# A change to a kernel

A Trainium2 kernel in raw Bass. Each change is traced through the code before it is run; then its result is given, and at the end why.

## The inputs

The reference program's inputs, by name, type and shape:

~~~text
L0_attn_a_x: float32 [4, 512, 256]
L0_attn_a_log_decay: float32 [16]
L0_attn_a_Wq: float32 [256, 256]
L0_attn_a_Wk: float32 [256, 256]
L0_attn_a_Wv: float32 [256, 256]
L0_attn_a_Wo: float32 [256, 256]
L0_attn_a_Wg1: float32 [256, 16]
L0_attn_a_Wg2: float32 [16, 256]
L0_attn_a_norm_w: float32 [256]
L0_attn_b_Wq: float32 [256, 256]
L0_attn_b_Wk: float32 [256, 64]
L0_attn_b_Wv: float32 [256, 64]
L0_attn_b_Wout: float32 [256, 256]
L0_ffn_gate_weight: float32 [32, 256]
L0_ffn_gate_up_proj: float32 [32, 192, 256]
L0_ffn_down_proj: float32 [32, 256, 96]
~~~

## The kernel

This version passes the check below. Parts that the changes do not touch are left out, as marked.

~~~python
from contextlib import ExitStack, contextmanager
import concourse.bass as bass
import numpy as np
from concourse import mybir
F32 = mybir.dt.float32
F32R = mybir.dt.float32r
I32 = mybir.dt.int32
U32 = mybir.dt.uint32
ALU = mybir.AluOpType
ACT = mybir.ActivationFunctionType
AX = mybir.AxisListType
P = 128
B, N, D = 4, 512, 256
TT = N // P
NT = B * TT
KD = D // P
H, HD = 16, 16
KV = 4
G = H // KV
# ... lines 20 to 24 left out
QKV = D + 2 * KV * HD
# ... lines 26 to 40 left out
AREA = 4 * TT * H * HD + TT * QKV + 3 * 4 * TT * KV * HD
# ... lines 42 to 45 left out
    def sem(name):
        given.append(nc.alloc_semaphore(name))
        return given[-1]
# ... lines 49 to 51 left out
class Area:
    def __init__(self, nc, ctx, name, columns):
        ctx.enter_context(nc.sbuf_tensor(name, [P, columns], F32))
        self.nc, self.name, self.end = nc, name, nc.sbuf_base
        self.start = self.end - 4 * columns
class Placer:
    def __init__(self, area, use, at=None):
        self.area, self.use, self.at = area, use, area.start if at is None else at
    def take(self, name, shape, dt):
        size = int(np.prod(shape[1:])) * 4
        v = self.area.nc.alloc_sbuf_tensor_at(f"{self.use}_{name}", shape, dt, offset=self.at)
        self.at += (size + 31) // 32 * 32
        assert self.at <= self.area.end
# ... lines 65 to 70 left out
    def __init__(self, eng, sem, base=0):
        self.eng, self.sem, self.base, self.n = eng, sem, base, 0
# ... lines 73 to 82 left out
def product(nc, out, stationary, moving, start, stop):
    pairs = [(s, m, sp, mp) for s, m in zip(stationary, moving) for sp, mp in PASSES]
    for i, (s, m, sp, mp) in enumerate(pairs):
        last = nc.tensor.matmul(out, s.hi if sp == "hi" else s.lo, m.hi if mp == "hi" else m.lo,
                                start=start and i == 0, stop=stop and i == len(pairs) - 1,
                                skip_group_check=True)
    return last
def lightning(nc, X, ident, ps, d, area, routing, xs_dram, tables_loaded, first_loads, x_loaded, load_down):
    HH = H // KD
    QUADS = H // 4
    UNITS = QUADS * TT
    HT2 = TT // 2
    W = HT2 * P
    STEPS_AHEAD = UNITS // 2
    DRAIN = 11
    FINAL = 2 * QUADS + 2
    BY_ACT = 36
    SPREAD = ((0, 1), (2,), (4,), (5,), (6,), (7,), (8,), (9, 11), (10,), (12,), (13, 14), (15,), (16,))
    SPREAD_LAST = ((0, 1), (2,), (4,), (5,), (6,), (7,), (8,), (), (), (9, 11), (10,), (), (12,), (13,))
# ... lines 102 to 104 left out
    with ExitStack() as ctx:
        signal = ctx.enter_context(signals(nc))
        def sb(n, shape, dt=F32):
            return ctx.enter_context(nc.sbuf_tensor(f"a_{n}", shape, dt))
        def sem(n):
            return signal(f"a_{n}")
# ... lines 111 to 115 left out
        w_qkv_hi = until_projected.take("w_qkv", [P, KD, 3 * D], F32R)
        split_at = until_projected.at
        w_qkv = Parts(w_qkv_hi, until_projected.take("w_qkv_lo", [P, KD, 3 * D], F32R))
        w_qkv_raw = Placer(area, "a_raw", split_at).take("w_qkv", [P, KD, 3 * D], F32)
# ... lines 120 to 123 left out
        ld_heads = sb("ld_heads", [P, H])
# ... lines 125 to 131 left out
        decay = sb("decay", [P, H, P])
        q_decay = sb("q_decay", [P, KD, P])
        k_decay = sb("k_decay", [P, H])
        k_left = sb("k_left", [P, H])
        chunk_decay = sb("chunk_decay", [P, KD])
        xn = sb("xn", [P, HT2, D])
# ... lines 138 to 148 stand in the diff
        state = sb("state", [P, 2, KD, HH * PAD])
        outer = sb("outer", [P, KD, HH * PAD])
        o_t = sb("o_t", [P, 2, N])
        og = sb("og", [P, 2, D])
        sq = sb("sq", [P, D])
        ss = sb("ss", [P, H])
        ms = sb("ms", [P, H])
        root = sb("root", [P, H])
        rrms = sb("rrms", [P, H])
        og_norm = sb("og_norm", [P, D])
        og_t = parts("og_t", [P, KD, P])
        norm = Norm(nc, sb, signal, "a_ln", xn, HT2)
        vec = sem("vec")
        early_loaded, const_loaded, late_loaded = sem("early_loaded"), sem("const_loaded"), sem("late_loaded")
        w_hi_done, w_lo_done = sem("w_hi_done"), sem("w_lo_done")
# ... lines 164 to 173 stand in the diff
        o_ready, o_sb, o_turned, og_ready = sem("o_ready"), sem("o_sb"), sem("o_turned"), sem("og_ready")
        sq_ready, ss_ready, ms_ready, rrms_ready = sem("sq_ready"), sem("ss_ready"), sem("ms_ready"), sem("rrms_ready")
        scaled, normed = sem("scaled"), sem("normed")
        og_turned, og_hi, og_lo = sem("og_turned"), sem("og_hi"), sem("og_lo")
        y_ready, y_added = sem("y_ready"), sem("y_added")
# ... lines 179 to 181 left out
        early = [(w_qkv, w_qkv_raw, d["Wqkv"]), (w_g1, w_g1_raw, d["Wg1"])]
# ... lines 183 to 187 left out
        def some(count):
            return not isinstance(count, int) or count > 0
        def exists(chunk):
            return not isinstance(chunk, int) or 0 <= chunk < NT
        def first(b):
            return isinstance(b, int) and b == 0
# ... lines 194 to 198 left out
        def steps_at(unit):
            for f in range(B - 1):
                at, table = unit - (f + 1) * UNITS - FINAL, SPREAD_LAST if f == B - 2 else SPREAD
                if 0 <= at < len(table):
                    for step in table[at]:
# ... lines 204 to 217 left out
        def scatters_at(unit):
            for k in range(sent_until(unit), sent_until(unit + 1)):
                yield k // routing.ALL, k % routing.ALL
            at = 2 * (unit - B * UNITS - 2 * QUADS)
            if 0 <= at < IN_DRAIN:
                yield B - 2, at
                yield B - 2, at + 1
        def next_half(u, b):
            nth = u // STEPS_AHEAD + 1
            return 2 * b + nth, nth % 2
        def front_of(s, g):
# ... lines 229 to 234 stand in the diff
            return X[:, bass.ds(b * TT + h * HT2, HT2), :]
        def split_loaded(eng, loads, loaded):
            eng.wait_ge(loaded, 16 * len(loads))
            for w, raw, _ in loads:
# ... lines 239 to 245 left out
        def _(sp):
            first_loads(sp, 0)
            sp.dma_start(ident[:, :], d["ident"]).then_inc(ident_loaded, 16)
# ... lines 249 to 255 left out
            sp.wait_ge(kv_sb, NT)
            load_down(sp)
        @block.tensor
        def _(pe):
            def project(s, g):
                x = [xt[:, k, :] for k in range(KD)]
                front, alone = front_of(s, g), isinstance(g, int) and g == 0
# ... lines 263 to 268 stand in the diff
                    if s == 2:
                        norm.wait_low(pe, g, KD - 1)
                        pe.wait_ge(w_lo_done, len(early))
                    elif not alone:
                        pe.wait_ge(q_sb, g + 1)
                    for m in range(KD):
                        o = (s - 2) * D + m * P
                        ins = product(nc, front[:, m * W:(m + 1) * W], [w_qkv[:, k, o:o + P] for k in range(KD)],
                                      x, True, True)
                    ins.then_inc(q_ready if s == 2 else k_ready, 1)
                if s == 4:
                    if not alone:
                        pe.wait_ge(k_sb, g + 1)
                    product(nc, front[:, 0:W], [w_g1[:, k, :] for k in range(KD)], x, True,
                            True).then_inc(g1_ready, 1)
                if s in (5, 7):
                    t = (s - 5) // 2
                    if alone:
# ... lines 287 to 300 stand in the diff
                    ins.then_inc(gate_ready, 1)
            def scores(i, b):
                n, q = i // QUADS, i % QUADS
                if UNITS * b + i < BY_ACT:
                    pe.wait_ge(mask_ready, UNITS * b + i + 1)
                else:
                    pe.wait_ge(mask_copied, UNITS * b + i - BY_ACT + 1)
                if q == 0 and n % HT2 == 0:
                    pe.wait_ge(k_sb, 2 * b + n // HT2 + 1)
                if some(UNITS * b + i - 1):
                    pe.wait_ge(weight_ready, UNITS * b + i - 1)
# ... lines 312 to 324 stand in the diff
                n, q = i // QUADS, i % QUADS
                c = TT * b + n
                if q == 0:
                    pe.wait_ge(kv_sb, c + 1)
                    if some(c):
                        pe.wait_ge(o_sb, c)
                    if n == 1:
                        pe.wait_ge(outer_masked, (TT - 1) * b + 1)
# ... lines 333 to 339 stand in the diff
                                     q_dec[:, n % 2, q // 2, :], start=(q == 0), stop=False,
                                     skip_group_check=True)
                pe.wait_ge(weight_ready, UNITS * b + i + 1)
                for j in range(4):
                    ins = nc.tensor.matmul(out[j * PAD:(j + 1) * PAD, :], v_pad[:, n, 4 * q + j, :],
# ... lines 345 to 348 left out
            def finish(n, q, b):
                c = TT * b + n
                if q == 1 and exists(c - 3):
# ... lines 352 to 354 left out
                    product(nc, ps[:, bank_y, D:2 * D], [og_t[:, k, :] for k in range(KD)],
                            [w_o[:, k, :] for k in range(KD)], True, True).then_inc(y_ready, 1)
                if q == 1 and exists(c - 1):
                    pe.wait_ge(o_sb, c)
                    if some(c - 1):
                        pe.wait_ge(og_ready, c - 1)
                    for j in range(QUADS):
                        ins = nc.tensor.transpose(ps[:, bank_turned, j * P:(j + 1) * P],
                                                  o_t[:, (n - 1) % 2, j * P:(j + 1) * P], ident[:, :])
                    ins.then_inc(o_turned, 1)
                if q == 3 and exists(c - 2):
                    pe.wait_ge(normed, c - 1)
                    if some(c - 2):
                        pe.wait_ge(y_added, c - 2)
                    for k in range(KD):
                        ins = nc.tensor.transpose(ps[:, bank_y, k * P:(k + 1) * P],
                                                  og_norm[:, k * P:(k + 1) * P], ident[:, :])
                    ins.then_inc(og_turned, 1)
            def body(b):
                for u in range(UNITS):
# ... lines 375 to 380 left out
                    elif not first(b):
                        output(UNITS - 1, b - 1)
                    finish(n, q, b)
                    if is_next(u, b):
                        g, h = next_half(u, b)
                        project(u % STEPS_AHEAD, g)
# ... lines 387 to 393 left out
            for s in range(STEPS_AHEAD):
                if s == 6:
                    pe.wait_ge(const_loaded, 16 * len(consts))
                project(s, 0)
# ... lines 398 to 403 left out
        def _(act):
            def project(s, g, h):
                front, cols = front_of(s, g), slice(h * W, (h + 1) * W)
                if s == 1:
                    act.wait_ge(norm.turned, KD * (g + 1))
                    nc.scalar.copy(xt.hi[:, :, :],
                                   front.rearrange("p (k n) -> p k n", k=KD)).then_inc(norm.hi_ready, KD)
                if s == 2:
                    act.wait_ge(q_ready, g + 1)
                    nc.scalar.activation(q_t[:, :, cols], front.rearrange("p (m n) -> p m n", m=KD),
                                         ACT.Silu).then_inc(q_sb, 1)
                if s == 3:
                    act.wait_ge(k_ready, g + 1)
                    nc.scalar.activation(k_t[:, :, cols], front.rearrange("p (m n) -> p m n", m=KD),
                                         ACT.Silu).then_inc(k_sb, 1)
                if s == 4:
                    act.wait_ge(g1_ready, g + 1)
                    nc.scalar.copy(g1[:, :], front[:, 0:W]).then_inc(g1_sb, 1)
# ... lines 422 to 430 stand in the diff
                    nc.scalar.activation(gate[:, HT2 * h:HT2 * (h + 1), :],
                                         front.rearrange("p (t n) -> p t n", t=HT2),
                                         ACT.Sigmoid).then_inc(gate_sb, 1)
            def finish(n, q, b):
                c = TT * b + n
                if q == 0 and exists(c - 1):
                    act.wait_ge(o_ready, c)
                    if some(c - 2):
                        act.wait_ge(o_turned, c - 2)
                    nc.scalar.copy(o_t[:, (n - 1) % 2, :], ps[:, bank_o, :]).then_inc(o_sb, 1)
                if q == 2 and exists(c - 1):
                    act.wait_ge(og_ready, c)
                    if some(c - 1):
                        act.wait_ge(ss_ready, c - 1)
                    nc.scalar.activation(sq[:, :], og[:, (n - 1) % 2, :], ACT.Square).then_inc(sq_ready, 1)
                if q == 3 and exists(c - 2):
                    act.wait_ge(og_turned, c - 1)
                    if some(c - 2):
# ... lines 449 to 451 left out
            def mask(unit):
                if BY_ACT <= unit < B * UNITS:
                    u = unit % UNITS
                    n, q = u // QUADS, u % QUADS
                    if q == 0 and n % HT2 == 0:
                        act.wait_ge(q_sb, 2 * (unit // UNITS) + n // HT2 + 1)
# ... lines 458 to 462 left out
            def body(b):
                for u in range(UNITS):
                    mask(UNITS * b + u + 1)
                    finish(u // QUADS, u % QUADS, b)
                    if is_next(u, b):
                        g, h = next_half(u, b)
                        project(u % STEPS_AHEAD, g, h)
# ... lines 470 to 474 left out
            for s in range(STEPS_AHEAD):
                project(s, 0, 0)
                if s == 1:
                    act.wait_ge(const_loaded, 16 * len(consts))
                    for h in range(H):
# ... lines 480 to 484 left out
                    nc.scalar.activation(k_decay[:, :], k_left[:, :], ACT.Exp)
# ... lines 486 to 494 left out
        def _(pool):
            def mask(u, b):
# ... lines 497 to 499 left out
                if q == 0 and n % HT2 == 0:
                    pool.wait_ge(q_sb, 2 * b + n // HT2 + 1)
                if some(UNITS * b + u - 1):
                    pool.wait_ge(score_ready, UNITS * b + u - 1)
                src = q_t[:, q // 2, n * P:(n + 1) * P][:, None, :].broadcast_to([P, 4, P])
                rows = head_rows[:, (q % 2) * 4:(q % 2) * 4 + 4][:, :, None].broadcast_to([P, 4, P])
                nc.gpsimd.tensor_tensor(q_mask[:, q % 2, :, :], src, rows, ALU.mult).then_inc(mask_ready, 1)
            def finish(n, q, b):
                c = TT * b + n
                if q == 0 and exists(c - 2):
                    pool.wait_ge(ms_ready, c - 1)
                    if some(c - 2):
                        pool.wait_ge(scaled, c - 2)
                    nc.gpsimd.tensor_tensor(rrms[:, :], ms[:, :], root[:, :], ALU.pow).then_inc(rrms_ready, 1)
            def body(b):
                for u in range(UNITS):
# ... lines 516 to 520 left out
                    if u % STEPS_AHEAD == STEPS_AHEAD - 1 and not last(b):
                        norm.invert(pool, 2 * b + u // STEPS_AHEAD + 2)
# ... lines 523 to 541 left out
        def _(dve):
# ... lines 543 to 545 left out
                assert steps.n == norm.steps
            def project(s, g, h, b):
                if s == 0:
                    norm.scale(dve, g, x_half(g, h, b))
                if s == 1:
# ... lines 551 to 566 stand in the diff
                q = u % QUADS
                dve.wait_ge(score_ready, UNITS * b + u + 1)
                nc.vector.tensor_tensor(weights[:, q % 2, :, :],
                                        ps[:, bank_s + q % 2, :].rearrange("p (j c) -> p j c", j=4),
                                        decay[:, 4 * q:4 * q + 4, :], ALU.mult).then_inc(weight_ready, 1)
            def own_blocks(n, b):
                dve.wait_ge(outer_ready, (TT - 1) * b + n + 1)
                if n == 0 and not first(b):
                    dve.wait_ge(o_ready, TT * b)
                    dve.wait_ge(state_ready, (TT - 2) * b)
                if n >= 1 and some((TT - 2) * b + n - 1):
                    dve.wait_ge(state_ready, (TT - 2) * b + n - 1)
                dst = state[:, 1, :, :] if n == 0 else outer[:, :, :]
                ins = nc.vector.tensor_tensor(dst, ps[:, bank_kv, :].rearrange("p (m c) -> p m c", m=KD),
                                              diagonal[:, None, :].broadcast_to([P, KD, HH * PAD]), ALU.mult)
                ins.then_inc(outer_masked, 1)
            def next_state(n, b):
# ... lines 584 to 587 left out
                for m in range(KD):
                    ins = nc.vector.scalar_tensor_tensor(out=state[:, (n + 1) % 2, m, :], in0=state[:, n % 2, m, :],
                                                         scalar=chunk_decay[:, m:m + 1], in1=outer[:, m, :],
                                                         op0=ALU.mult, op1=ALU.add)
                ins.then_inc(state_ready, 1)
            def finish(n, q, b):
# ... lines 594 to 602 left out
                if q == 1 and exists(c - 1):
                    dve.wait_ge(o_turned, c)
                    dve.wait_ge(gate_sb, 2 * b + (n - 1) // HT2 + 1)
                    if some(c - 2):
                        dve.wait_ge(normed, c - 2)
                    src = ps[:, bank_turned, :].rearrange("p (h e) -> p h e", e=PAD)[:, :, 0:HD]
                    nc.vector.tensor_tensor(og[:, (n - 1) % 2, :].rearrange("p (h e) -> p h e", e=HD), src,
                                            gate[:, (n - 1) % TT, :].rearrange("p (h e) -> p h e", e=HD),
                                            ALU.mult).then_inc(og_ready, 1)
                if q == 2 and exists(c - 2):
                    rows = og[:, n % 2, :].rearrange("p (h e) -> p h e", e=HD)
                    dve.wait_ge(rrms_ready, c - 1)
                    nc.vector.tensor_tensor(rows, rows, rrms[:, :, None].broadcast_to([P, H, HD]),
                                            ALU.mult).then_inc(scaled, 1)
                    dve.wait_ge(scaled, c - 1)
                    if some(c - 2):
                        dve.wait_ge(og_turned, c - 2)
                    nc.vector.tensor_tensor(og_norm[:, :], og[:, n % 2, :], norm_w[:, :], ALU.mult).then_inc(normed, 1)
                if q == 3 and exists(c - 1):
# ... lines 622 to 625 left out
                    if some(c - 1):
                        dve.wait_ge(rrms_ready, c - 1)
                    nc.vector.tensor_scalar(ms[:, :], ss[:, :], 1.0 / HD, 1e-5, ALU.mult, ALU.add).then_inc(ms_ready, 1)
            def route(unit):
                for step, f in steps_at(unit):
                    if step == 0:
                        dve.wait_ge(y_added, TT * (f + 1))
                    if (step, f) == (0, 0):
                        dve.wait_ge(tables_loaded, 16 * routing.TABLES)
                    routing.vector(dve, step, f, banks_route)
# ... lines 636 to 642 stand in the diff
                        own_blocks(n, b)
                    if q == 3 and 1 <= n < TT - 1:
                        next_state(n, b)
                    finish(n, q, b)
                    if is_next(u, b):
                        g, h = next_half(u, b)
                        project(u % STEPS_AHEAD, g, h, b + (1 if h == 0 else 0))
                    if u % STEPS_AHEAD == STEPS_AHEAD - 1 and not last(b):
                        if first(b) and u < STEPS_AHEAD:
                            dve.wait_ge(x_loaded[1], 16)
                        h = u // STEPS_AHEAD
                        statistics(2 * b + h + 2, h, b + 1)
# ... lines 655 to 661 left out
            project(1, 0, 0, 0)
            statistics(1, 1, 0)
            dve.wait_ge(const_loaded, 16 * len(consts))
            nc.vector.tensor_scalar(k_left[:, :], ld_heads[:, :], left[:, 0:1], None,
                                    ALU.mult).then_inc(k_left_done, 1)
            dve.wait_ge(decay_raw, 2)
# ... lines 668 to 673 stand in the diff
                finish(u // QUADS, u % QUADS, B - 1)
                route(UNITS * (B - 1) + u)
class Norm:
    def __init__(self, nc, take, signal, name, xn, tiles=TT):
        def sb(n, shape):
            return take(f"{name}_{n}", shape, F32)
        def sem(n):
            return signal(f"{name}_{n}")
# ... lines 682 to 711 left out
    def scale(self, eng, f, x):
# ... lines 713 to 715 left out
        for t in range(self.tiles):
            self.nc.vector.tensor_scalar(self.xn[:, t, :], x[:, t, :], self.mean_var[:, t, 0:1],
                                         self.rstd[:, t:t + 1], ALU.subtract, ALU.mult).then_inc(self.xn_ready, 1)
    def turn(self, eng, f, k, ident, bank):
        eng.wait_ge(self.xn_ready, self.tiles * (f + 1))
        for t in range(self.tiles):
            ins = self.nc.tensor.transpose(bank[:, t * P:(t + 1) * P], self.xn[:, t, k * P:(k + 1) * P],
                                           ident[:, :])
        ins.then_inc(self.turned, 1)
    def high(self, eng, f, k, xt, bank):
        eng.wait_ge(self.turned, KD * f + k + 1)
        self.nc.scalar.copy(xt.hi[:, k, :], bank[:, 0:self.tiles * P]).then_inc(self.hi_ready, 1)
    def low(self, eng, f, k, xt, bank):
        eng.wait_ge(self.hi_ready, KD * f + k + 1)
        self.nc.vector.tensor_tensor(xt.lo[:, k, :], bank[:, 0:self.tiles * P], xt.hi[:, k, :].bitcast(F32),
# ... lines 731 to 733 left out
class Tables:
    def __init__(self, nc, sb):
# ... lines 736 to 742 left out
        self.first = sb("first", [P, E])
# ... lines 744 to 747 left out
class Routing:
# ... lines 749 to 753 left out
    def __init__(self, nc, take, signal, name, X, ident, tables, rows, xt, tab, pads, index):
        def sb(n, shape, dt=F32):
            return take(f"{name}_{n}", shape, dt)
        def sem(n):
            return signal(f"{name}_{n}")
        self.nc, self.X, self.ident, self.tables = nc, X, ident, tables
        self.rows, self.xt, self.tab, self.pads, self.index = rows, xt, tab, pads, index
# ... lines 761 to 788 left out
        self.before = sb("before", [P, TT + 1, E])
# ... lines 790 to 845 left out
    def tensor(self, pe, step, f, banks, apart=False):
        nc, ps = self.nc, banks
        if step in (4, 5):
# ... lines 849 to 855 left out
            for t in range(TT):
                ins = nc.tensor.transpose(ps[k][:, t * P:(t + 1) * P], self.x_rows(f)[:, t, k * P:(k + 1) * P],
                                          self.ident[:, :])
            ins.then_inc(self.turned, 1)
        if step == 6:
            pe.wait_ge(self.xt_ready, KD * (f + 1))
            for t in range(TT):
                for k in range(KD):
                    ins = nc.tensor.matmul(ps[2][:, t * E:(t + 1) * E], self.xt[:, k, t * P:(t + 1) * P],
# ... lines 865 to 875 left out
    def scalar(self, act, step, f, banks):
        nc = self.nc
        if step in (4, 5):
            k = step - 4
            act.wait_ge(self.turned, KD * f + k + 1)
            nc.scalar.copy(self.xt[:, k, :], banks[k]).then_inc(self.xt_ready, 1)
# ... lines 882 to 884 left out
    def vector(self, dve, step, f, banks):
# ... lines 886 to 888 left out
        def each(v, n):
            return v[:, :, None].broadcast_to([P, TT, n])
# ... lines 891 to 899 left out
        if step == 2:
# ... lines 901 to 904 left out
            for t in range(TT):
                nc.vector.tensor_scalar(rows[:, t, 0:D], self.X[:, f * TT + t, :], self.mean_var[:, t, 0:1],
                                        self.rstd[:, t:t + 1], ALU.subtract, ALU.mult).then_inc(self.xn_ready, 1)
# ... lines 908 to 914 left out
        if step == 7:
# ... lines 916 to 921 left out
            steps(nc.vector.tensor_tensor(self.prob[:, :, 0:E], self.ex[:, :, :], each(self.rden, E), ALU.mult))
# ... lines 923 to 947 left out
        if step == 9:
# ... lines 949 to 953 left out
            steps(nc.vector.tensor_tensor(self.renorm[:, :, :], self.best[:, :, :], each(self.rtotal, TOPK),
                                          ALU.mult))
            steps.settle()
            steps(nc.vector.tensor_tensor_scan(self.nth.rearrange("p t e -> p (t e)"),
                                               self.ones8[:, 0:TT * E],
                                               self.chosen[:, :, :].rearrange("p t e -> p (t e)"), 0.0, ALU.mult,
                                               ALU.add))
            for t in range(TT):
                steps(nc.vector.tensor_tensor_scan(self.cum[:, t, :], self.ones8[:, 0:TOPK], self.renorm[:, t, :],
                                                   0.0, ALU.mult, ALU.add))
# ... lines 964 to 967 left out
        if step == 10:
# ... lines 969 to 971 left out
            steps(nc.vector.tensor_tensor(self.kept[:, :, :], self.best[:, :, 0:RANKS], self.active[:, :, :], ALU.mult))
# ... lines 973 to 985 left out
            steps(nc.vector.tensor_tensor(self.x_rows(f)[:, :, D:D + E], self.found[:, :, :], each(self.rmass, E),
                                          ALU.mult))
        if step == 12:
            dve.wait_ge(self.pos_ready, f + 1)
            steps.settle()
            steps(nc.vector.tensor_tensor(self.place[:, :, :], banks[3][:, 0:TT * E].rearrange("p (t e) -> p t e", e=E),
                                          self.chosen[:, :, :], ALU.mult))
# ... lines 993 to 1007 left out
        for n, (after, tiles) in enumerate(PHASES):
# ... lines 1009 to 1019 left out
    def count_tiles(self, dve, f):
# ... lines 1021 to 1024 left out
        steps(nc.vector.tensor_tensor(self.real[:, :, :], self.count[:, :, :],
                                      tables.first_row[:, None, :].broadcast_to([P, 2, E]), ALU.subtract))
# ... lines 1027 to 1034 left out
    def list_tiles(self, dve, step, n, tiles):
# ... lines 1036 to 1042 left out
        def each(v, q=Q):
            return v[:, None, :].broadcast_to([P, q, E])
        if step == 14:
# ... lines 1046 to 1062 left out
            steps(nc.vector.tensor_tensor_scan(flat(self.upto), self.ones8[:, 0:Q * E], flat(self.avail), 0.0, ALU.mult,
# ... lines 1064 to 1069 left out
        def twice(v):
            return flat(v)[:, None, :].broadcast_to([P, 2, Q * E])
        if step == 15:
            iota = tables.iota[:, :, None].broadcast_to([P, 2, Q * E])
# ... lines 1074 to 1078 left out
            steps(nc.vector.scalar_tensor_tensor(out=self.ahead[:, 0:Q, :], in0=self.ahead[:, 0:Q, :], scalar=float(P),
                                                 in1=each(tables.first), op0=ALU.mult, op1=ALU.add))
            steps.settle()
        if step == 16:
            steps(nc.vector.tensor_tensor(both(self.le), both(self.own),
                                          tables.expert[:, None, 0:Q * E].broadcast_to([P, 2, Q * E]), ALU.mult))
# ... lines 1085 to 1087 left out
            steps(nc.vector.tensor_tensor(both(self.own), both(self.own), twice(self.ahead), ALU.mult))
            steps.settle()
            steps(nc.vector.tensor_reduce(self.row[:, :], both(self.own), AX.X, ALU.add))
            steps(nc.vector.tensor_tensor(self.valid[:, :], self.valid[:, :], tables.shift[:, :], ALU.mult))
            steps.settle()
            steps(nc.vector.tensor_tensor(self.row[:, :], self.row[:, :], self.valid[:, :], ALU.add))
            if not final:
                steps(nc.vector.tensor_scalar(flat(self.used), flat(self.since), -1.0, float(tiles), ALU.mult, ALU.add))
# ... lines 1096 to 1108 left out
class Results:
# ... lines 1110 to 1116 left out
    def at(self, u):
        return (u - TILES // 2) % RESULTS
    def wait_free(self, eng, u):
        if u >= RESULTS:
            eng.wait_ge(self.scattered[self.at(u)], 32 * (u // RESULTS))
    def wait_scattered(self, eng, pairs):
        for u in range(max(0, pairs - RESULTS), pairs):
            eng.wait_ge(self.scattered[self.at(u)], 32 * (u // RESULTS + 1))
    def scatter(self, pool, u):
        i = self.at(u)
# ... lines 1127 to 1144 left out
def experts(nc, ident, ps, name, routing, w_gu, w_d, xs_dram, results, steps_at, scatters_at, results_at, loads_at,
# ... lines 1146 to 1156 left out
    with ExitStack() as ctx:
        signal = ctx.enter_context(signals(nc))
        def sb(n, shape, dt=F32):
            return ctx.enter_context(nc.sbuf_tensor(f"{name}_{n}", shape, dt))
        def sem(n):
            return signal(f"{name}_{n}")
# ... lines 1163 to 1180 left out
        def from_list(eng, engine, u, first, most):
            n, at = place(u)
            if at == 0:
                routing.wait_tiles(eng, n)
            return nc.values_load_multi_w_load_instructions(
                routing.tab[at:at + 1, n, first:first + 2], engines=[engine], min_val=0, max_val=most,
# ... lines 1187 to 1192 left out
        def _(sp):
            def load(u):
                n, at = place(u)
                if at == 0:
# ... lines 1197 to 1204 left out
            def store_pads(first, count):
                if first == 0:
                    sp.wait_ge(routing.padded, 1)
                rows = nc.values_load_multi_w_load_instructions(
                    routing.pads[0:1, first:first + count], engines=[mybir.EngineType.SP], min_val=0,
                    max_val=DUMMY - P, skip_runtime_bounds_check_because="an expert has at most every token")[1]
# ... lines 1211 to 1236 left out
        def _(pe):
            def turn(u):
# ... lines 1239 to 1241 left out
                for j in range(2):
                    for k in range(KD):
                        o = (KD * j + k) * P
                        ins = nc.tensor.transpose(ps[:, bank_x[u % 2], o:o + P], xs[:, u % RING, j, k * P:(k + 1) * P],
                                                  ident[:, :])
# ... lines 1247 to 1260 left out
            def turn_hidden(u):
# ... lines 1262 to 1264 left out
                for j in range(2):
                    ins = nc.tensor.transpose(ps[:, bank_h, j * P:(j + 1) * P], h[:, u % 2, j, :], ident[:, :])
# ... lines 1267 to 1291 left out
        def _(act):
# ... lines 1293 to 1297 left out
            def silu(u):
# ... lines 1299 to 1302 left out
                nc.scalar.activation(gate[:, u % 2, :, :], src, ACT.Silu).then_inc(silu_done, 1)
# ... lines 1304 to 1308 left out
            def keep_result(u):
                act.wait_ge(down_ready, u + 1)
                results.wait_free(act, u)
                nc.scalar.copy(results.ys[:, results.at(u), :, :],
# ... lines 1313 to 1327 left out
        def _(dve):
            def gated(u):
# ... lines 1330 to 1332 left out
                i = results.at(u)
# ... lines 1334 to 1340 left out
                for j in range(2):
                    share = xs[:, u % RING, j, bass.ds(experts[j] + D, 1)]
                    up = ps[:, bank_gu[u % 2], j * GU + INTER:(j + 1) * GU]
                    ins = nc.vector.scalar_tensor_tensor(out=h[:, u % 2, j, 0:INTER], in0=up, scalar=share,
                                                         in1=gate[:, u % 2, j, :], op0=ALU.mult, op1=ALU.mult)
# ... lines 1346 to 1366 left out
def attention(nc, X, ident, ps, d, area, turned_area, routing, xs_dram, results, load_down):
    PAIRS = H // 2
    SRC = 4 * HD
    GROUP = TT * 2
    UNITS = KV * GROUP
    ROT = D + KV * HD
    HEADS = H + KV
# ... lines 1374 to 1378 left out
    with ExitStack() as ctx:
        signal = ctx.enter_context(signals(nc))
        def sb(n, shape, dt=F32):
            return ctx.enter_context(nc.sbuf_tensor(f"b_{n}", shape, dt))
        def sem(n):
            return signal(f"b_{n}")
        w_qkv, w_qkv_raw = loaded_parts(nc, ctx, "b_w_qkv", [P, KD * QKV])
        wqkv = Parts(*(w.rearrange("p (k n) -> p k n", k=KD) for w in (w_qkv.hi[:, :], w_qkv.lo[:, :])))
# ... lines 1387 to 1390 left out
        xt = Parts(sb("xt_hi", [P, KD, N], F32R), sb("xt_lo", [P, KD, N], F32R))
        work = ahead.take("work", [P, TT * H * SRC], F32)
# ... lines 1393 to 1403 left out
        k_t = sb("k_t", [P, KV, N], F32R)
# ... lines 1405 to 1420 left out
        q_turned, k_turned, q_parts, k_parts = sem("q_turned"), sem("k_turned"), sem("q_parts"), sem("k_parts")
# ... lines 1422 to 1445 left out
        def first(b):
            return isinstance(b, int) and b == 0
# ... lines 1448 to 1451 left out
        def turn_bank(f, i):
            return 0 if first(f) and i < LATE and i % 2 == 1 else 4
# ... lines 1454 to 1463 left out
        def slots_of(spans, slot):
            at = 0
            for begin, end, each in spans:
                if begin <= slot < end:
                    return range(at + (slot - begin) * each, at + (slot - begin + 1) * each)
                at += (end - begin) * each
# ... lines 1470 to 1491 left out
        def _(sp):
# ... lines 1493 to 1500 left out
            sp.wait_ge(k_turned, KV * B)
# ... lines 1502 to 1504 left out
        def _(pe):
            def prepare(slot, f):
                if slot == 6:
                    if not first(f):
                        pe.wait_ge(q_parts, PAIRS * f)
                        pe.wait_ge(k_parts, KV * f)
                    for k in range(KD):
                        norm.turn(pe, f, k, ident, ps[:, 4 + k, :])
                if 9 <= slot < 9 + TT:
# ... lines 1514 to 1519 left out
                    product(nc, ps[:, 4 + t % 2, 0:QKV], [xt[:, k, t * P:(t + 1) * P] for k in range(KD)],
# ... lines 1521 to 1523 left out
            def turn(f, i):
# ... lines 1525 to 1536 left out
                for t in range(TT):
                    rows = q_stack[:, t * H + 2 * i:t * H + 2 * i + 2, :].rearrange("p r c -> p (r c)")
                    ins = nc.tensor.transpose(ps[:, turn_bank(f, i), t * P:(t + 1) * P], rows, ident[:, :])
                ins.then_inc(q_turned, 1)
                if i % 2 == 0:
                    for t in range(TT):
                        ins = nc.tensor.transpose(ps[:, turn_bank(f, i) + 1, t * P:(t + 1) * P],
                                                  k_stack[:, t * KV + i // 2, :], ident[:, :])
                    ins.then_inc(k_turned, 1)
            def logits(u, b):
# ... lines 1547 to 1550 left out
                if u < 2 and first(b):
                    pe.wait_ge(q_parts, LATE)
                    pe.wait_ge(k_parts, (LATE + 1) // 2)
                if u >= 2 or not first(b):
                    pe.wait_ge(exp_done, UNITS * b + u - 1)
                for j in range(2):
                    rows = slice(j * SRC, (j + 1) * SRC)
                    ins = nc.tensor.matmul(ps[:, 2 * (u % 2) + j, :], k_t[rows, g, st * P:(st + 1) * P],
                                           q_t[rows, 2 * g + jp, :], start=True, stop=True)
                ins.then_inc(logits_ready, 1)
            def values(i, b):
                g, st = i // TT, i % TT
                if st == 0:
                    pe.wait_ge(v_copied, KV * b + g + 1)
                    if g >= 1 or not first(b):
# ... lines 1566 to 1572 left out
            def turn_values(g, b):
# ... lines 1574 to 1578 left out
                elif not first(b):
                    pe.wait_ge(y_added, 2 * b)
                for t in range(TT):
                    ins = nc.tensor.transpose(ps[:, bank_out, t * P:(t + 1) * P], enc[:, t * P:(t + 1) * P],
                                              ident[:, :])
                ins.then_inc(enc_turned, 1)
            def turn_heads(y, b):
# ... lines 1586 to 1591 left out
                for k in range(KD):
                    for t in range(2):
                        ins = nc.tensor.transpose(heads_bank(y, b)[:, (2 * k + t) * P:(2 * k + t + 1) * P],
                                                  heads[:, 2 * y + t, k * P:(k + 1) * P], ident[:, :])
                ins.then_inc(heads_turned, 1)
            def project(y, b):
                pe.wait_ge(heads_lo, 2 * b + y + 1)
                if first(b) and y == 0:
                    pe.wait_ge(w_lo_done, 2)
                for t in range(2):
                    ins = product(nc, project_bank(y, b)[:, t * D:(t + 1) * D],
                                  [heads_t[:, k, t * P:(t + 1) * P] for k in range(KD)],
                                  [w_out[:, k, :] for k in range(KD)], True, True)
                ins.then_inc(y_ready, 1)
            def finish(slot, b):
# ... lines 1607 to 1612 left out
                if slot == 6:
                    project(0, b)
                if slot == 9:
                    project(1, b)
            def body(b, more):
                for u in range(UNITS):
# ... lines 1619 to 1621 left out
                    elif u == 1 and not first(b):
# ... lines 1623 to 1627 left out
                    if not first(b):
# ... lines 1629 to 1646 left out
        def _(act):
            def prepare(slot, f):
                if slot == 7:
                    for k in range(KD):
                        norm.high(act, f, k, xt, ps[:, 4 + k, :])
                if 10 <= slot < 10 + TT:
                    t = slot - 10
                    if t == 0 and not first(f):
# ... lines 1655 to 1679 left out
            def body(b, more):
                for u in range(UNITS):
                    if not first(b):
# ... lines 1683 to 1688 left out
                    if u == 0 and first(b):
                        results.wait_scattered(act, TILES // 2)
                    if u >= RING or not first(b):
# ... lines 1692 to 1697 left out
            nc.scalar.copy(w_qkv.hi[:, :], w_qkv_raw[:, :]).then_inc(w_hi_done, 1)
# ... lines 1699 to 1707 left out
        def _(pool):
            def prepare(slot, f):
                if slot == 1 and not first(f):
# ... lines 1711 to 1739 left out
        def _(dve):
            half = HD // 2
            def rotate(t, f, steps):
                def table(v, o, n):
                    return v[:, t, None, o:o + n].broadcast_to([P, HEADS, n])
                rows, cos_term, sin_term = (v[:, t, 0:ROT].rearrange("p (h e) -> p h e", e=HD)
                                            for v in (raw, term1, term2))
                if first(f) and t == 0:
                    dve.wait_ge(const_loaded, 16 * len(consts))
                dve.wait_ge(qkv_sb, TT * f + t + 1)
                if t > 0 or not first(f):
                    steps.settle()
                steps(nc.vector.tensor_tensor(cos_term, rows, table(cos, 0, HD), ALU.mult))
                steps(nc.vector.tensor_tensor(sin_term[:, :, 0:half], rows[:, :, half:HD], table(sin, 0, half),
                                              ALU.mult))
                steps(nc.vector.tensor_tensor(sin_term[:, :, half:HD], rows[:, :, 0:half], table(sin, half, half),
                                              ALU.mult))
                steps.settle()
            def prepare(slot, f, done):
# ... lines 1759 to 1763 left out
                if slot == 5:
                    if not first(f):
                        dve.wait_ge(q_turned, PAIRS * f)
                    norm.scale(dve, f, x_of(f))
                if slot == 8:
                    for k in range(KD):
                        norm.low(dve, f, k, xt, ps[:, 4 + k, :])
# ... lines 1771 to 1775 left out
                if slot == 10 + TT:
                    steps.settle()
                    nc.vector.tensor_scalar(mean_sq[:, 0, :], ssq[:, 0, :], 1.0 / D, 1e-6, ALU.mult, ALU.add)
                    nc.vector.tensor_scalar(mean_sq[:, 1, :], ssq[:, 1, :], 1.0 / (KV * HD), 1e-6, ALU.mult,
# ... lines 1780 to 1787 left out
                if slot == 17:
                    dve.wait_ge(rrms_ready, f + 1)
                    nc.vector.tensor_tensor(raw_q, raw_q, rrms[:, 0, :, None].broadcast_to([P, TT, D]), ALU.mult)
                    nc.vector.tensor_tensor(raw_k, raw_k, rrms[:, 1, :, None].broadcast_to([P, TT, KV * HD]),
                                            ALU.mult).then_inc(rotated, 1)
# ... lines 1793 to 1815 left out
            def k_out(f, i):
                if i % 2 == 0:
                    dve.wait_ge(k_turned, KV * f + i // 2 + 1)
                    nc.vector.tensor_copy(k_t[:, i // 2, :], ps[:, turn_bank(f, i) + 1, :]).then_inc(k_parts, 1)
            def encode(g, b):
                dve.wait_ge(values_done, STEPS * b + TT * (g + 1))
                if g >= 1 or not first(b):
                    dve.wait_ge(enc_turned, KV * b + g)
                nc.vector.tensor_copy(enc[:, :], ps[:, bank_values, :]).then_inc(enc_sb, 1)
            def normalise(g, b):
                dve.wait_ge(enc_turned, KV * b + g + 1)
                if g == 0 and not first(b):
# ... lines 1828 to 1831 left out
                nc.vector.tensor_tensor(by_head(heads[:, :, :])[:, :, g * G:(g + 1) * G, :], values[:, :, :, 0:HD],
                                        rsum[:, :, :, None].broadcast_to([P, TT, G, HD]),
                                        ALU.mult).then_inc(head_ready, 1)
# ... lines 1835 to 1893 left out
def program(nc, d, out):
    x_rows = d["x"].rearrange("b (t p) n -> p (b t) n", p=P)
    out_rows = out.rearrange("b (t p) n -> p (b t) n", p=P)
    with ExitStack() as ctx:
        signal = ctx.enter_context(signals(nc))
        def sb(n, shape, dt=F32):
            return ctx.enter_context(nc.sbuf_tensor(n, shape, dt))
        X = sb("X", [P, NT, D])
        ident = sb("ident", [P, P])
        ps = ctx.enter_context(nc.psum_tensor("ps", [P, 8, N], F32))
# ... lines 1904 to 1930 left out
        def first_loads(sp, part):
# ... lines 1932 to 1940 left out
            sp.dma_start(xs_dram[DUMMY:STORED, :].rearrange("(b p) n -> p b n", p=P),
                         tables.pad_rows[:, None, :].broadcast_to([P, E, ROW])).then_inc(dummy_stored, 16)
# ... lines 1943 to 1945 left out
        def steps_at(u, held):
# ... lines 1947 to 1950 left out
            at = u - len(listed) if held and u >= placed else u
# ... lines 1952 to 1954 left out
        def scatters_at(u, scattered):
# ... lines 1956 to 1959 left out
            at = 2 * (u - max(left, placed))
# ... lines 1961 to 1975 left out
        def sums_at(u, last):
            first, every, count = (59, 3, NT) if last else (66, 2, TT)
            at = u - first
# ... lines 1979 to 1990 left out
        for use in ("f", "g"):
            with signals(nc) as of_routing, ExitStack() as held:
                def take(n, shape, dt=F32):
                    return held.enter_context(nc.sbuf_tensor(n, shape, dt))
# ... lines 1995 to 2076 left out
~~~

## The check

Each version is built for the chip and then run in the instruction-level simulator with its race detector on. The run must end, and the outputs must be finite and agree with the reference within bounds. A version can fail by a data race, a semaphore race, a deadlock, NaN or inf, wrong values, a read of memory that it has not written, or a refusal by the build. The simulator fills memory that was never written with NaN and refuses most reads of bytes that still belong to an earlier tile.

## Change 1, to the kernel above

~~~diff
--- before.py
+++ after.py
@@ -138,11 +138,10 @@
         xt = parts("xt", [P, KD, W])
         q_t = sb("q_t", [P, KD, N])
         k_t = sb("k_t", [P, KD, N])
-        k_tok = sb("k_tok", [P, TT, D])
         v_pad = sb("v_pad", [P, TT, H, PAD])
         g1 = sb("g1", [P, W])
         gate = sb("gate", [P, TT, D])
-        k_dec = sb("k_dec", [P, 2, D])
+        k_dec = sb("k_dec", [P, TT, D])
         q_dec = sb("q_dec", [P, 2, KD, P])
         q_mask = sb("q_mask", [P, 2, 4, P])
         weights = sb("weights", [P, 2, 4, P])
@@ -164,10 +163,10 @@
         k_left_done, decay_raw, decay_done = sem("k_left_done"), sem("decay_raw"), sem("decay_done")
         v_zero, root_set = sem("v_zero"), sem("root_set")
         q_ready, q_sb, k_ready, k_sb = sem("q_ready"), sem("q_sb"), sem("k_ready"), sem("k_sb")
-        kv_ready, kv_sb = sem("kv_ready"), sem("kv_sb")
+        kv_ready, kv_sb, k_turned = sem("kv_ready"), sem("kv_sb"), sem("k_turned")
         g1_ready, g1_sb = sem("g1_ready"), sem("g1_sb")
         gate_ready, gate_sb = sem("gate_ready"), sem("gate_sb")
-        dec_ready, mask_ready = sem("dec_ready"), sem("mask_ready")
+        k_dec_ready, dec_ready, mask_ready = sem("k_dec_ready"), sem("dec_ready"), sem("mask_ready")
         score_ready, weight_ready = sem("score_ready"), sem("weight_ready")
         mask_copied = sem("mask_copied")
         outer_ready, outer_masked, state_ready = sem("outer_ready"), sem("outer_masked"), sem("state_ready")
@@ -229,6 +228,8 @@
             if isinstance(g, int) and g == 0:
                 return ps[:, (bank_front, bank_y, bank_turned)[(s - 1) % 3], :]
             return ps[:, bank_front, :]
+        def turned_until(g, t):
+            return (TT - 1) * (g // 2) + HT2 * (g % 2) + t
         def is_next(u, b):
             return not (last(b) and u >= STEPS_AHEAD)
         def x_half(g, h, b):
@@ -263,6 +264,7 @@
                 if s == 1:
                     if some(g):
                         pe.wait_ge(kv_sb, HT2 * g)
+                        pe.wait_ge(k_dec_ready, turned_until(g, 0))
                     for k in range(KD):
                         norm.turn(pe, g, k, ident, front[:, k * W:(k + 1) * W])
                 if s in (2, 3):
@@ -287,14 +289,23 @@
                         pe.wait_ge(q_sb if t == 0 else g1_sb, 1)
                     else:
                         pe.wait_ge(g1_sb if t == 0 else gate_sb, g + 1)
-                    product(nc, front, [xt[:, k, t * P:(t + 1) * P] for k in range(KD)],
-                            [w_qkv[:, k, D:3 * D] for k in range(KD)], True, True).then_inc(kv_ready, 1)
+                    product(nc, front[:, 0:D], [xt[:, k, t * P:(t + 1) * P] for k in range(KD)],
+                            [w_qkv[:, k, 2 * D:3 * D] for k in range(KD)], True, True).then_inc(kv_ready, 1)
+                    if alone:
+                        pe.wait_ge(k_sb, 1)
+                    if HT2 * (g % 2) + t < TT - 1:
+                        at = (HT2 * (g % 2) + t) * P
+                        for k in range(KD):
+                            ins = nc.tensor.transpose(front[:, D + k * P:D + (k + 1) * P], k_t[:, k, at:at + P],
+                                                      ident[:, :])
+                        ins.then_inc(k_turned, 1)
                 if s == 6:
                     pe.wait_ge(g1_sb, g + 1)
                     if alone:
                         pe.wait_ge(k_sb, 1)
                     else:
                         pe.wait_ge(kv_sb, HT2 * g + 1)
+                        pe.wait_ge(k_dec_ready, turned_until(g, 1))
                     for t in range(HT2):
                         ins = nc.tensor.matmul(front[:, t * D:(t + 1) * D], g1[:, t * P:(t + 1) * P], w_g2[:, :],
                                                start=True, stop=True)
@@ -312,13 +323,13 @@
                 nc.tensor.matmul(ps[:, bank_s + q % 2, :], k_t[:, q // 2, n * P:(n + 1) * P],
                                  q_mask[:, q % 2, :, :], start=True, stop=True).then_inc(score_ready, 1)
             def outer_product(n, b):
-                pe.wait_ge(dec_ready, 2 * (TT * b + n) + 1)
+                pe.wait_ge(k_dec_ready, (TT - 1) * b + n + 1)
                 pe.wait_ge(kv_sb, TT * b + n + 1)
                 if some((TT - 1) * b + n):
                     pe.wait_ge(outer_masked, (TT - 1) * b + n)
                 for m in range(KD):
                     ins = nc.tensor.matmul(ps[:, bank_kv, m * HH * PAD:(m + 1) * HH * PAD],
-                                           k_dec[:, n % 2, m * P:(m + 1) * P],
+                                           k_dec[:, n, m * P:(m + 1) * P],
                                            v_pad[:, n, m * HH:(m + 1) * HH, :], start=True, stop=True)
                 ins.then_inc(outer_ready, 1)
             def output(i, b):
@@ -333,7 +344,7 @@
                     if n >= 2:
                         pe.wait_ge(state_ready, (TT - 2) * b + n - 1)
                     if n >= 1:
-                        pe.wait_ge(dec_ready, 2 * (c + 1))
+                        pe.wait_ge(dec_ready, (TT - 1) * b + n)
                 out = ps[:, bank_o, q * P:(q + 1) * P]
                 if n >= 1:
                     nc.tensor.matmul(out, state[:, n % 2, q // 2, (q % 2) * P:(q % 2 + 1) * P],
@@ -422,9 +433,8 @@
                 if s in (5, 7):
                     t = (s - 5) // 2
                     act.wait_ge(kv_ready, HT2 * g + t + 1)
-                    nc.scalar.activation(k_tok[:, HT2 * h + t, :], front[:, 0:D], ACT.Silu)
                     nc.scalar.activation(v_pad[:, HT2 * h + t, :, 0:HD],
-                                         front[:, D:2 * D].rearrange("p (h e) -> p h e", e=HD),
+                                         front[:, 0:D].rearrange("p (h e) -> p h e", e=HD),
                                          ACT.Silu).then_inc(kv_sb, 1)
                 if s == 6:
                     act.wait_ge(gate_ready, g + 1)
@@ -551,16 +561,20 @@
                     dve.wait_ge(norm.hi_ready, KD * (g + 1))
                     nc.vector.tensor_tensor(xt.lo[:, :, :], front_of(s, g).rearrange("p (k n) -> p k n", k=KD),
                                             xt.hi[:, :, :].bitcast(F32), ALU.subtract).then_inc(norm.lo_ready, KD)
+                if s in (5, 7) and HT2 * h + (s - 5) // 2 < TT - 1:
+                    t = HT2 * h + (s - 5) // 2
+                    dve.wait_ge(k_turned, (TT - 1) * b + t + 1)
+                    if some(b):
+                        dve.wait_ge(outer_ready, (TT - 1) * (b - 1) + t + 1)
+                    nc.vector.tensor_tensor(k_dec[:, t, :].rearrange("p (h e) -> p h e", e=HD),
+                                            front_of(s, g)[:, D:2 * D].rearrange("p (h e) -> p h e", e=HD),
+                                            k_decay[:, :, None].broadcast_to([P, H, HD]),
+                                            ALU.mult).then_inc(k_dec_ready, 1)
             def decayed(n, b):
                 c = TT * b + n
-                dve.wait_ge(kv_sb, c + 1)
                 dve.wait_ge(q_sb, 2 * b + n // HT2 + 1)
                 if some(c - 1):
                     dve.wait_ge(o_ready, c - 1)
-                nc.vector.tensor_tensor(k_dec[:, n % 2, :].rearrange("p (h e) -> p h e", e=HD),
-                                        k_tok[:, n, :].rearrange("p (h e) -> p h e", e=HD),
-                                        k_decay[:, :, None].broadcast_to([P, H, HD]),
-                                        ALU.mult).then_inc(dec_ready, 1)
                 nc.vector.tensor_tensor(q_dec[:, n % 2, :, :], q_t[:, :, n * P:(n + 1) * P], q_decay[:, :, :],
                                         ALU.mult).then_inc(dec_ready, 1)
             def weigh(u, b):
@@ -636,7 +650,7 @@
             def body(b):
                 for u in range(UNITS):
                     n, q = u // QUADS, u % QUADS
-                    if q == 0:
+                    if q == 0 and n >= 1:
                         decayed(n, b)
                     weigh(u, b)
                     if q == 2 and n < TT - 1:
@@ -668,6 +682,8 @@
             nc.vector.tensor_tensor(decay[:, :, :], decay[:, :, :], causal[:, None, :].broadcast_to([P, H, P]),
                                     ALU.mult).then_inc(decay_done, 1)
             dve.wait_ge(decay_done, 1)
+            for s in (5, 7):
+                project(s, 0, 0, 0)
             split_rest(dve, late, len(early))
             batches(body)
             for u in range(UNITS, UNITS + DRAIN):
~~~

### Trace

1. The diff, hunk by hunk.
- Buffers: `k_tok` [P,4,256] goes; `k_dec` grows from [P,2,D] to [P,TT,D].
- Semaphores: `k_turned` and `k_dec_ready` are added; `dec_ready` stays.
- `turned_until(g, t)` = 3*(g//2) + 2*(g%2) + t.
- PE s=1: added wait on `k_dec_ready`.
- PE s=5,7: the product now yields only V into `front[:, 0:D]`; then K is transposed from `k_t` into `front[:, D:2D]`, for chunks 0 to 2. PE s=6: added `k_dec_ready` wait.
- `outer_product`: waits on `k_dec_ready`, reads `k_dec[:, n]`. `output`: new `dec_ready` target.
- ACT s=5,7: only the V Silu, from `front[:, 0:D]`.
- DVE: `project` writes `k_dec` from `front[:, D:2D]`; `decayed` writes only `q_dec`, for n>=1; the prologue calls `project(5)` and `project(7)` before `split_rest`.

2. Space and constants. N=512, D=256, TT=4, HT2=2, W=256, QUADS=4, UNITS=16, STEPS_AHEAD=8. SBUF loses 4096 bytes per partition and gains 2048. One PSUM bank holds 512 fp32, so V (columns 0-255) and turned K (256-511) together are exactly one bank.

3. Does the transposed K equal the removed one? `k_t` is silu(k) with dims on partitions and tokens on columns. Transposing `k_t[:, k, at:at+P]` into columns D+k*P gives tokens by dims k*P..k*P+127, the layout of `k_tok`. The operands are F32 with `ident`, like the `o_t` transpose. Values agree.

4. Is `k_t` ready? For g=0, `pe.wait_ge(k_sb, 1)` is added. For g>0, s=4 already ran `pe.wait_ge(k_sb, g + 1)` on the same engine. Closed. `% 2` and `<` on g need an integer; `steps_at` and `mask` already compare `UNITS * b + u`, so b is an integer.

5. Counts. `k_turned`: batch b gives t=0 and 1 at g=2b, t=2 at g=2b+1, three in all; DVE waits 3b+t+1. With `next_half`, u=5 gives h=1 and batch b, u=13 gives h=0 and b+1, matching the DVE argument. `turned_until`: g=1 at s=1 waits 2, at s=6 waits 3; g=2 at s=1 waits 3, at s=6 waits 4; g=7 at s=6 waits 12. Each equals the reads made before that bank's reuse.

`dec_ready` now gains 3 per batch, and the wait 3b+n names chunk n's write. `outer_product` waits 3b+n+1, the right `k_dec` write.

6. Removed waits. DVE loses `kv_sb, c + 1` and `dec_ready, 2 * (...) + 1`. Could `xt.lo` be overwritten before the kv product has read it? DVE s=1 waits `norm.hi_ready`, which follows ACT's `norm.turned` wait, and PE issues that turn after the kv products; MATMULs complete in program order. `q_dec[n%2]` reuse is still held by `o_ready, c - 1`. `k_dec` reuse is held by `outer_ready, 3(b-1)+t+1`.

Who writes `k_decay` before the prologue read? ACT does, in its s=1 block, before its s=3 `k_sb`; the chain `k_sb`, PE transpose, `k_turned` puts the DVE read behind it. ACT is strict FIFO. `k_decay`'s own neighbouring increments are left out.

7. Deadlock? In the prologue DVE waits `k_turned` 1 and 2 before `split_rest`. PE at s=5 needs `q_sb`, the early weights and `k_sb`; at s=6 `g1_sb` and constants; at s=7 `g1_sb`. None shown needs the late splits. In a middle trip, u=5: DVE has done `weigh(5)` and `finish` before its project, the place where `project(1)` already waits for PE through ACT. At u=13 of batch b-1, `outer_ready` for n=0 and 1 came from units near 2 and 6. No cycle in the printed lines.

8. Now the shared bank. Is ACT's V read ordered against PE's K transposes? PE issues
`product(nc, front[:, 0:D], ...).then_inc(kv_ready, 1)`,
and only then
`nc.tensor.transpose(front[:, D + k * P:D + (k + 1) * P], ...)`.
ACT does `act.wait_ge(kv_ready, HT2 * g + t + 1)` and reads `front[:, 0:D]` at once. That increment fires when the product finishes, before either transpose has to. Nothing in ACT's path waits for `k_turned`, and nothing between product and transpose makes PE wait for `kv_sb`.

First trip, g=0, s=5: `front_of` gives (5-1)%3=1, `bank_y`. The intervening `pe.wait_ge(k_sb, 1)` does not separate them: ACT emits `k_sb` at s=3, before it reaches s=5, so whenever ACT is at its V read the PE wait is satisfiable. Both engines use all 128 partitions of that bank. At g=1, s=5, `bank_front`, no wait stands between at all.

9. Do disjoint columns excuse this? The bytes differ, 0-255 against 256-511. The Trainium skill on PSUM says two engines on one bank and quadrant collide whatever the columns, that hardware does not arbitrate, and that a semaphore must guard by bank. It also counts read against read.

10. A second pair: DVE waits only `k_turned` and reads `front[:, D:2 * D]`, while ACT may still be in its V Silu of `front[:, 0:D]` in that bank. DVE has no `kv_sb` wait left, and ACT none for `k_dec_ready`. Unordered too.

11. Is the base code strict about this? In `finish`, the PE transposes into `bank_y` columns 0:D wait `y_added, c - 2`, which guards the reader of columns D:2D. At s=1, ACT waits for `KD * (g + 1)` turns, both halves of the bank, before its copy. In the old s=5,7 ACT alone read the bank after one finished product. So the printed neighbours keep two engines out of one bank, and the new step does not.

12. Other places. Later reuse of the bank is covered: s=6 and s=1 wait both `kv_sb` and `k_dec_ready`. `start` flags of the transposes may clear bits of the V half, but that product is finished and V's data stays, so its values survive. The prologue's `bank_y` is next used after `outer_product` has waited `k_dec_ready`.

13. Weighing. Data flow, counts and space hold. The fault is the concurrent access to one PSUM bank: PE's K transposes against ACT's V read, first at g=0, s=5, then ACT's read against DVE's read. The first pair is likely to overlap on every trip, since the transposes follow the product directly. The forecast is a bank conflict, reported as a data race; the doubt is whether the detector judges by bank or by byte.

Verdict before the run: it fails with a data race (chance of passing: 22 in 100).

### Result

The version failed with a data race.

~~~text
PsumBankConflict: PSUM bank conflict (core 0): Activation READ(ps) and the earlier PE WRITE(ps) both use PSUM bank 2, partitions 0-31, and nothing orders them: the earlier instruction is PE instruction #42 and engine Activation is only synchronized with PE instructions through #40.
Prior Instruction I-147 :  PE Matmult out=[dt.float32@ps_set+1408:[[4096, 128], [1, 128]]] in=[dt.float32@ident_set:[[128, 128], [1, 128]], dt.float32@a_k_t_set+512:[[1024, 128], [1, 128]]] start_tensor_calc=True stop_tensor_calc=True is_transpose=True tile_size=(128, 128) tile_position=(0, 0)  update:S[a_k_turned]++1
Current Instruction I-1704 : ACT Activation wait:S[a_kv_ready]>=1 out=[dt.float32@a_v_pad_set:[[2048, 128], [32, 16], [1, 16]]] in=[dt.float32@ps_set+1024:[[4096, 128], [1, 256]], 0, 1, 0] func=ActivationFunctionType.Silu  update:S[a_kv_sb]++1
~~~

## Trying a fix

Steps 8 and 10 found it. PE instruction #42, the transpose that raises `a_k_turned`, writes bank 2 from 1408. Activation reads the bank from 1024 after `a_kv_ready` >= 1, covering PE only through #40. ACT needs `k_turned`; step 10's DVE read needs `kv_sb`.

~~~diff
--- before.py
+++ after.py
@@ -434,4 +434,6 @@
                     t = (s - 5) // 2
                     act.wait_ge(kv_ready, HT2 * g + t + 1)
+                    if HT2 * h + t < TT - 1:
+                        act.wait_ge(k_turned, turned_until(g, t) + 1)
                     nc.scalar.activation(v_pad[:, HT2 * h + t, :, 0:HD],
                                          front[:, 0:D].rearrange("p (h e) -> p h e", e=HD),
@@ -565,4 +567,5 @@
                     t = HT2 * h + (s - 5) // 2
                     dve.wait_ge(k_turned, (TT - 1) * b + t + 1)
+                    dve.wait_ge(kv_sb, TT * b + t + 1)
                     if some(b):
                         dve.wait_ge(outer_ready, (TT - 1) * (b - 1) + t + 1)
~~~

ACT now starts after both transposes of chunks 0 to 2, and DVE after ACT's read, so one engine at a time holds the bank. The counts are 3b+t+1 for `k_turned` and 4b+t+1 for `kv_sb`, with t the chunk. ACT's V copy waits for no DVE work of a later unit, so no cycle shows. The remaining risk is a fault hidden by the early stop, such as an ordering that rested on removed waits. Chance of passing: 85 in 100.

The patched version passed the check.

The run confirms that the bank conflict is gone and that no other fault showed in the simulator; the patched version was not run on a chip. The patch cures the fault. It gives up the overlap of ACT's V read with the K transposes, and of DVE's read with ACT's. The added `kv_sb` wait was not tested alone, so the run does not prove that the check would report that pair. No other printed place needs mending.

## Why change 1 failed

The deciding rule is the Trainium skill's, on PSUM: order access by bank × quadrant, reads against reads included. Before the change ACT alone read the bank at s=5 and 7, after one finished product, so `kv_ready` was enough.

A chip could be harmed where two accesses overlap in time: the skill reports `PSUM_COLLISION` for such pairs, disjoint columns included, with wrong data likely for the reader.

The trace in hindsight. The forecast was right, by the real cause. Step 8 decided it, and step 9 supplied the rule.

Step 6 is false in "DVE loses `kv_sb, c + 1` and `dec_ready, 2 * (...) + 1`": of these two DVE loses only the `kv_sb` wait. The `dec_ready` wait was PE's, in `outer_product`, where `k_dec_ready, (TT - 1) * b + n + 1` replaces it.

A smaller slip changes nothing. Step 10's "DVE waits only `k_turned`" omits the `outer_ready` wait from batch 1 on, which does not order ACT's read.

Step 6's writer of `k_decay` and step 12's next use of `bank_y` rest partly on left-out lines.

The message settles step 13's doubt: disjoint columns of bank 2 are reported. The ACT and DVE pair of step 10 was not run to a report; the patched version orders it by `kv_sb`.

To carry over. When a change puts a second product or transpose into other columns of a PSUM bank that an engine already reads, check that every PE write into the quadrants of that bank that the engine reads is ordered before or after its read, and that two readers of the same bank and quadrant on different engines are ordered.
